# Hand-over from the projection phase to the attention phase: constant loads issued early, store waits moved later, and the window load's bounds dropped

A Trainium2 kernel in raw Bass, reviewed for correctness before it was run.

## The reference

~~~python
import numpy as np
import jax
import jax.numpy as jnp
def _softmax(x, axis=-1):
    return jax.nn.softmax(x, axis=axis)
def _gelu(x):
    return jax.nn.gelu(x, approximate=True)
def _silu(x):
    return jax.nn.silu(x)
def _sigmoid(x):
    return jax.nn.sigmoid(x)
def _layernorm(x, axis=-1, eps=1e-05):
    m = jnp.mean(x, axis=axis, keepdims=True)
    v = jnp.var(x, axis=axis, keepdims=True)
    return (x - m) / jnp.sqrt(v + eps)
def _scatter_add(tgt, idx, src, axis=0):
    return tgt.at[idx].add(src)
def _segment_sum(src, seg, n):
    return jax.ops.segment_sum(src, seg, n)
kernel_name = 'mk_xattn_ffn_d1_seqx_r8_b92c80'
def setup_inputs(seed: int=0):
    np.random.seed(seed)
    _w = jnp.asarray
    def _rec_inputs():
        import jax
        import jax.numpy as jnp
        _rk = jax.random.key(seed)
        x = 7.22e-05 + 1 * jax.random.normal(jax.random.fold_in(_rk, 1), (64, 64, 256), jnp.float32)
        _lenS = 64 - jax.random.randint(jax.random.fold_in(_rk, 7), (64,), 0, max(1, 64 // 4) + 1, jnp.int32)
        _lenS2 = 64 - jax.random.randint(jax.random.fold_in(_rk, 8), (64,), 0, max(1, 64 // 4) + 1, jnp.int32)
        _ctx_2048P = jax.random.normal(jax.random.fold_in(_rk, 11), (64, 16, 256), jnp.float32)
        _ctx_2048c = jax.random.dirichlet(jax.random.fold_in(_rk, 511), 0.3 * jnp.ones((16,), jnp.float32), (64, 64))
        _ctx_2048t = jnp.einsum('bsk,bkd->bsd', _ctx_2048c, _ctx_2048P)
        _ctx_2048t = _ctx_2048t * jax.lax.rsqrt(jnp.mean(jnp.square(_ctx_2048t)) + 1e-12) * 0.953939
        ctx_2048 = 4.13588e-05 + 0.999923 * (_ctx_2048t + 0.3 * jax.random.normal(jax.random.fold_in(_rk, 611), (64, 64, 256), jnp.float32))
        return (x, ctx_2048)
    x, ctx_2048 = _rec_inputs()
    def _L0_xattn_setup():
        import jax, jax.numpy as jnp
        import numpy as np
        import math
        EMBED = 256
        HEADS = 32
        GROUPS = 8
        GROUP_HEADS = HEADS // GROUPS
        HEAD_DIM = EMBED // HEADS
        B, S = (4, 128)
        key = jax.random.key(seed)
        ks = jax.random.split(key, 8)
        sc = 0.02
        return {'q': jax.random.normal(ks[0], (B, S, EMBED), jnp.float32), 'k': jax.random.normal(ks[1], (B, S, EMBED), jnp.float32), 'v': jax.random.normal(ks[2], (B, S, EMBED), jnp.float32), 'Wq': jax.random.normal(ks[3], (EMBED, EMBED), jnp.float32) * sc, 'Wk': jax.random.normal(ks[4], (GROUPS * HEAD_DIM, EMBED), jnp.float32) * sc, 'Wv': jax.random.normal(ks[5], (GROUPS * HEAD_DIM, EMBED), jnp.float32) * sc, 'Wfc': jax.random.normal(ks[6], (EMBED, EMBED), jnp.float32) * sc, 'bfc': jnp.zeros((EMBED,), jnp.float32)}
    _L0_xattn_all = _L0_xattn_setup()
    _L0_xattn_in = {k: v for k, v in _L0_xattn_all.items() if k in ('Wq', 'Wk', 'Wv', 'Wfc', 'bfc')}
    del _L0_xattn_all
    def _L0_ffn_setup():
        import jax, jax.numpy as jnp
        import numpy as np
        from jax import lax
        TOP_K = 2
        N_EXPERTS = 8
        key = jax.random.key(seed)
        ks = jax.random.split(key, 7)
        B, S, H, I, E = (4, 256, 256, 176, N_EXPERTS)
        s_h = 1.0 / np.sqrt(H)
        s_i = 1.0 / np.sqrt(I)
        return {'hidden_states': jax.random.normal(ks[0], (B, S, H), jnp.float32), 'gate_w': jax.random.normal(ks[1], (E, H), jnp.float32) * s_h, 'w1': jax.random.normal(ks[2], (E, H, 2 * I), jnp.float32) * s_h, 'w2': jax.random.normal(ks[3], (E, I, H), jnp.float32) * s_i, 'sw1': jax.random.normal(ks[4], (I, H), jnp.float32) * s_h, 'sw2': jax.random.normal(ks[5], (I, H), jnp.float32) * s_h, 'sw3': jax.random.normal(ks[6], (H, I), jnp.float32) * s_i}
    _L0_ffn_all = _L0_ffn_setup()
    _L0_ffn_in = {k: v for k, v in _L0_ffn_all.items() if k in ('gate_w', 'w1', 'w2', 'sw1', 'sw2', 'sw3')}
    del _L0_ffn_all
    return {'x': x, 'ctx_2048': ctx_2048, 'L0_xattn_Wq': _L0_xattn_in['Wq'], 'L0_xattn_Wk': _L0_xattn_in['Wk'], 'L0_xattn_Wv': _L0_xattn_in['Wv'], 'L0_xattn_Wfc': _L0_xattn_in['Wfc'], 'L0_xattn_bfc': _L0_xattn_in['bfc'], 'L0_ffn_gate_w': _L0_ffn_in['gate_w'], 'L0_ffn_w1': _L0_ffn_in['w1'], 'L0_ffn_w2': _L0_ffn_in['w2'], 'L0_ffn_sw1': _L0_ffn_in['sw1'], 'L0_ffn_sw2': _L0_ffn_in['sw2'], 'L0_ffn_sw3': _L0_ffn_in['sw3']}
def reference(x, ctx_2048, L0_xattn_Wq, L0_xattn_Wk, L0_xattn_Wv, L0_xattn_Wfc, L0_xattn_bfc, L0_ffn_gate_w, L0_ffn_w1, L0_ffn_w2, L0_ffn_sw1, L0_ffn_sw2, L0_ffn_sw3):
    import jax
    import jax.numpy as jnp
    def _L0_xattn_ref(q, k, v, Wq, Wk, Wv, Wfc, bfc):
        import jax, jax.numpy as jnp
        import numpy as np
        import math
        EMBED = 256
        HEADS = 32
        GROUPS = 8
        GROUP_HEADS = HEADS // GROUPS
        HEAD_DIM = EMBED // HEADS
        B, S = (4, 128)
        N, S_, _ = q.shape
        qh = (q @ Wq.T).reshape(N, S_, HEADS, HEAD_DIM).transpose(0, 2, 1, 3)
        kh = (k @ Wk.T).reshape(N, S_, GROUPS, HEAD_DIM).transpose(0, 2, 1, 3)
        vh = (v @ Wv.T).reshape(N, S_, GROUPS, HEAD_DIM).transpose(0, 2, 1, 3)
        kh = jnp.repeat(kh, GROUP_HEADS, axis=1)
        vh = jnp.repeat(vh, GROUP_HEADS, axis=1)
        score = jnp.einsum('bhqd,bhkd->bhqk', qh, kh) / math.sqrt(HEAD_DIM)
        attn = jax.nn.softmax(score, axis=-1)
        out = jnp.einsum('bhqk,bhkd->bhqd', attn, vh)
        out = out.transpose(0, 2, 1, 3).reshape(N, S_, EMBED)
        return out @ Wfc.T + bfc
    def _L0_ffn_ref(hidden_states, gate_w, w1, w2, sw1, sw2, sw3):
        import jax, jax.numpy as jnp
        import numpy as np
        from jax import lax
        TOP_K = 2
        N_EXPERTS = 8
        B, S, H = hidden_states.shape
        x = hidden_states.reshape(-1, H)
        T = x.shape[0]
        logits = jnp.einsum('th,eh->te', x.astype(jnp.float32), gate_w.astype(jnp.float32))
        scores = jax.nn.softmax(logits, axis=-1)
        topk_w, topk_idx = lax.top_k(scores, TOP_K)
        topk_w = topk_w / (topk_w.sum(-1, keepdims=True) + 1e-20)
        topk_w = topk_w.astype(hidden_states.dtype)
        cw = jnp.zeros((T, N_EXPERTS), hidden_states.dtype).at[jnp.arange(T)[:, None], topk_idx].add(topk_w)
        def body(acc, ew):
            w1e, w2e, cwe = ew
            h = x @ w1e
            g, u = jnp.split(h, 2, axis=-1)
            y = jax.nn.silu(g) * u @ w2e
            return (acc + cwe[:, None] * y, None)
        moe, _ = lax.scan(body, jnp.zeros_like(x), (w1, w2, cw.T))
        moe = moe.reshape(B, S, H)
        shared = jnp.einsum('bsi,hi->bsh', jax.nn.silu(jnp.einsum('bsh,ih->bsi', hidden_states, sw1)) * jnp.einsum('bsh,ih->bsi', hidden_states, sw2), sw3)
        return moe + shared
    x = x + _L0_xattn_ref(_layernorm(x, axis=-1), ctx_2048, ctx_2048, L0_xattn_Wq, L0_xattn_Wk, L0_xattn_Wv, L0_xattn_Wfc, L0_xattn_bfc)
    x = x + _L0_ffn_ref(_layernorm(x, axis=-1), L0_ffn_gate_w, L0_ffn_w1, L0_ffn_w2, L0_ffn_sw1, L0_ffn_sw2, L0_ffn_sw3)
    return x
_drawn_inputs = setup_inputs
def setup_inputs(seed=0):
    import zlib
    import numpy as np
    out = dict(_drawn_inputs(seed))
    spreads = {'L0_xattn_bfc': (0.0, 0.1)}
    factors = {'L0_xattn_Wq': 4.81, 'L0_xattn_Wk': 5.024}
    for name, (base, spread) in spreads.items():
        noise = np.random.default_rng([zlib.crc32(name.encode()), seed]).standard_normal(out[name].shape)
        drawn = base * np.exp(spread * noise) if base else spread * noise
        out[name] = jnp.asarray(drawn.astype(out[name].dtype))
    for name, factor in factors.items():
        out[name] = (out[name] * factor).astype(out[name].dtype)
    return out
~~~

## The kernel before

This version passed the check below.

Parts that the change does not touch are left out, as marked.

~~~python
import math
from contextlib import ExitStack
import concourse.bass as bass
from concourse import mybir
F32 = mybir.dt.float32
BF16 = mybir.dt.bfloat16
I32 = mybir.dt.int32
U32 = mybir.dt.uint32
ALU = mybir.AluOpType
ACT = mybir.ActivationFunctionType
AX = mybir.AxisListType
P = 128
BATCH, SEQ, EMBED = 64, 64, 256
TOKENS = BATCH * SEQ
TILES = TOKENS // P
HALVES = EMBED // P
HEADS, GROUPS, HEAD_DIM = 32, 8, 8
KV = GROUPS * HEAD_DIM
CHUNK_TILES = 4
CHUNK = CHUNK_TILES * P
CHUNKS = TOKENS // CHUNK
RUN = CHUNK_TILES * SEQ
SCALE = 1.0 / math.sqrt(HEAD_DIM)
EPS = 1e-5
Q_PART = (0, 0, 0, 1, 1, 2)
K_PART = (0, 1, 2, 0, 1, 0)
UNITS = 4
HP = HEADS // 2
EXPERTS, INNER, TOP_K = 8, 176, 2
INNER_B = INNER - P
def run_slots(eng, total, first, period, slot):
    turns = (total - first) // period
    while turns > 0 and first + turns * period > total - 1:
        turns -= 1
    if turns < 2:
        return 0
    for s in range(first):
        slot(s, 0)
    if turns > 0:
        with eng.Fori(0, turns) as r:
            for i in range(period):
                slot(first + i, r)
    return first + turns * period
def held(eng, value):
    return value if isinstance(value, int) else eng.to_reg(value)
class Sizes:
    pass
def load_operands(sp, io, keep, c, b):
    q_op, k_op, qkv_in = keep.q_op, keep.k_op, keep.qkv_in
    for a in range(2):
        for n in range(len(Q_PART)):
            rows = slice(64 * a + HEAD_DIM * n, 64 * a + HEAD_DIM * (n + 1))
            sp.dma_start(k_op[b][rows, :, a, :],
                         io.k_dram[K_PART[n] * KV:(K_PART[n] + 1) * KV, bass.ds(c, 1),
                                   a * RUN:(a + 1) * RUN]
                         .rearrange("(g d) c n -> d g (c n)", d=HEAD_DIM)).then_inc(qkv_in[b], 16)
            sp.dma_start(q_op[b][rows, :, :],
                         io.q_dram[Q_PART[n] * EMBED:(Q_PART[n] + 1) * EMBED, bass.ds(c, 1),
                                   a * RUN:(a + 1) * RUN]
                         .rearrange("(h d) c n -> d h (c n)", d=HEAD_DIM)).then_inc(qkv_in[b], 16)
def project_phase(nc, ctx0, io, keep):
    with ExitStack() as ctx:
        def sb(name, shape, dt):
            return ctx.enter_context(nc.sbuf_tensor(name, shape, dt))
        def psum(name, shape, dt):
            return ctx.enter_context(nc.psum_tensor(name, shape, dt))
        def sem(name):
            return ctx.enter_context(nc.semaphore(name))
# ... lines 69 to 81 left out
        k_parts = sb("k_parts", [KV, 2, 3, CHUNK], BF16)
        k_rest = sb("k_rest", [KV, CHUNK], F32)
        v_t = sb("v_t", [P, 2, CHUNK], F32)
        xt_ps = [psum(f"xt_ps{i}", [P, CHUNK], F32) for i in range(HALVES)]
        q_ps = [psum(f"q_ps{i}", [P, CHUNK], F32) for i in range(HALVES)]
        kv_ps = psum("kv_ps", [P, CHUNK], F32)
        v_ps = psum("v_ps", [P, CHUNK_TILES, KV], F32)
        weights_in = sem("weights_in")
        x_in, ctx_in = [sem(f"x_in{b}") for b in range(2)], [sem(f"ctx_in{b}") for b in range(2)]
        stats_done, stats_ready, eps_added, rstd_ready, half_set = (
            sem("stats_done"), sem("stats_ready"), sem("eps_added"), sem("rstd_ready"), sem("half_set"))
        xn_ready, xt_done, xt_ready = sem("xn_ready"), sem("xt_done"), sem("xt_ready")
        q_done, kv_done, vt_done = sem("q_done"), sem("kv_done"), sem("vt_done")
        q1_ready, q_rest_ready, q2_ready, q3_ready = (
            sem("q1_ready"), sem("q_rest_ready"), sem("q2_ready"), sem("q3_ready"))
        k1_ready, k_rest_ready, k2_ready, k3_ready = (
            sem("k1_ready"), sem("k_rest_ready"), sem("k2_ready"), sem("k3_ready"))
        v_t_ready, v_ready = sem("v_t_ready"), sem("v_ready")
        blocks_set, bias_added = sem("blocks_set"), sem("bias_added")
        zeros_set = sem("zeros_set")
        stored = [sem(f"stored{b}") for b in range(2)]
        STORED = 2 * 16
        block = ctx.enter_context(nc.Block())
        @block.sync
        def _(sp):
            def load_x(k, c, b):
                if k >= 2:
                    sp.wait_ge(stats_ready, CHUNK_TILES * (c - 1))
                sp.dma_start(x_sb[:, bass.ds(c * CHUNK_TILES, CHUNK_TILES), :],
                             io.x[bass.ds(c * CHUNK, CHUNK), :].rearrange("(i p) f -> p i f", p=P)
                             ).then_inc(x_in[b], 16)
            def load_context(k, c, b):
                if k >= 2:
                    sp.wait_ge(kv_done, c - 1)
                sp.dma_start(ctx_t[:, b], io.ctx_t[bass.ds(c * P, P)]).then_inc(ctx_in[b], 16)
            def store(c, b):
                sp.wait_ge(q3_ready, HALVES * (c + 1))
                sp.dma_start(io.q_dram[:, bass.ds(c, 1)].rearrange("(t p) c n -> p t (c n)", p=P),
                             q_parts[:, b].rearrange("p t h n -> p (t h) n")).then_inc(stored[b], 16)
                sp.wait_ge(k3_ready, c + 1)
                sp.dma_start(io.k_dram[:, bass.ds(c, 1)].rearrange("(t p) c n -> p t (c n)", p=KV),
                             k_parts[:, b]).then_inc(stored[b], 16)
            def slot(k, r):
                s = k + 2 * r
                if k == 0:
                    load_x(0, 0, 0)
                if k <= CHUNKS - 2:
                    load_x(k + 1, s + 1, (k + 1) % 2)
                if k == 0:
                    sp.dma_start(ident[:], io.ident).then_inc(weights_in, 16)
                    sp.dma_start(wq[:], io.wq).then_inc(weights_in, 16)
                if k >= 3:
                    if k == CHUNKS - 1:
                        sp.wait_ge(stored[(k - 3) % 2], STORED * ((k - 3) // 2))
                    store(s - 3, (k - 3) % 2)
                if k <= CHUNKS - 1:
                    load_context(k, s, k % 2)
                if k == 0:
                    sp.dma_start(wkv[:], io.wkv).then_inc(weights_in, 16)
                    sp.dma_start(bias_sb[:], io.bias.partition_broadcast(P)).then_inc(weights_in, 16)
                    sp.dma_start(blank_rows[:], io.blank_rows).then_inc(weights_in, 16)
                if k == CHUNKS - 1:
                    sp.wait_ge(zeros_set, 4)
                    load_operands(sp, io, keep, 0, 0)
            for s in range(run_slots(sp, CHUNKS, 3, 2, slot), CHUNKS + 3):
                slot(s, 0)
            for b in range(2):
                sp.wait_ge(stored[b], STORED * (CHUNKS // 2))
        @block.gpsimd
        def _(pool):
            nc.gpsimd.memset(minus_half[:], -0.5).then_inc(half_set, 1)
            pool.wait_ge(half_set, 1)
            def reciprocal_deviation(c):
                b = c % 2
                pool.wait_ge(stats_ready, CHUNK_TILES * (c + 1))
                if c >= 2:
                    pool.wait_ge(xn_ready, CHUNK_TILES * (c - 1))
                nc.gpsimd.tensor_scalar(var_eps[:, b], mean_var[:, b, :, 1], EPS, None, ALU.add
                                        ).then_inc(eps_added, 1)
                pool.wait_ge(eps_added, c + 1)
                nc.gpsimd.tensor_tensor(rstd[:, b], var_eps[:, b], minus_half[:], ALU.pow
                                        ).then_inc(rstd_ready, 1)
            def add_bias(c):
                pool.wait_ge(xn_ready, CHUNK_TILES * (c + 1))
                tiles = slice(c * CHUNK_TILES, (c + 1) * CHUNK_TILES)
                nc.gpsimd.tensor_tensor(x_sb[:, tiles, :], x_sb[:, tiles, :],
                                        bias_sb[:].unsqueeze(1).to_broadcast([P, CHUNK_TILES, EMBED]), ALU.add
                                        ).then_inc(bias_added, 1)
            for c in range(CHUNKS + 2):
# ... lines 171 to 178 left out
                if c == len(keep.zeroed):
                    pool.wait_ge(zeros_set, c)
                    pool.wait_ge(bias_added, c - 1)
                    for a in range(2):
                        if a == 1:
                            pool.wait_ge(blocks_set, len(keep.v_op))
                        rows = slice(a * SEQ, (a + 1) * SEQ)
                        for v_op in keep.v_op:
                            ones = v_op[rows, :, :, 16 * a + 8:16 * a + 16].rearrange("p i g d -> p (i g) d")
# ... lines 188 to 192 left out
        def _(dve):
            def moments(k, c, b, turn):
                dve.wait_ge(x_in[b], 16 * (turn + 1))
                for i in range(CHUNK_TILES):
                    nc.vector.bn_stats(stats[:, b, i, :], x_sb[:, bass.ds(c * CHUNK_TILES + i, 1), :]
                                       ).then_inc(stats_done, 1)
                for i in range(CHUNK_TILES):
# ... lines 200 to 203 left out
            def normalise(k, c, b):
# ... lines 205 to 207 left out
                for i in range(CHUNK_TILES):
                    nc.vector.tensor_scalar(xn[:, b, i, :], x_sb[:, bass.ds(c * CHUNK_TILES + i, 1), :],
                                            mean_var[:, b, i, 0:1], rstd[:, b, i:i + 1],
                                            ALU.subtract, ALU.mult).then_inc(xn_ready, 1)
# ... lines 212 to 230 left out
            def keep_values(c):
                dve.wait_ge(vt_done, c + 1)
                nc.vector.tensor_copy(keep.v_all[:, bass.ds(c * CHUNK_TILES, CHUNK_TILES), :], v_ps[:]
                                      ).then_inc(v_ready, 1)
            def slot(k, r):
# ... lines 236 to 249 left out
        def _(act):
# ... lines 251 to 259 left out
            def split_large(k, c, b, turn):
                if k >= 2:
                    act.wait_ge(stored[b], STORED * turn)
                for h in range(HALVES):
                    act.wait_ge(q_done, HALVES * c + h + 1)
# ... lines 265 to 324 left out
            def slot(k, r):
                s = k + 2 * r
                if k <= CHUNKS - 1:
                    transpose_x(k, s, k % 2)
                if 1 <= k <= CHUNKS:
                    project(k - 1, s - 1, (k - 1) % 2, (k - 1) // 2 + r)
                if k >= 2:
                    transpose_v(k - 2, s - 2, k % 2)
            for s in range(run_slots(pe, CHUNKS, 3, 2, slot), CHUNKS + 2):
                slot(s, 0)
def attention_phase(nc, ctx0, io, keep):
    with ExitStack() as ctx:
        def sb(name, shape, dt):
            return ctx.enter_context(nc.sbuf_tensor(name, shape, dt))
        def psum(name, shape, dt):
            return ctx.enter_context(nc.psum_tensor(name, shape, dt))
        def sem(name):
            return ctx.enter_context(nc.semaphore(name))
        x_sb, ident = keep.x_sb, keep.ident
        q_op, k_op = keep.q_op, keep.k_op
        v_op, qkv_in, v_placed = keep.v_op, keep.qkv_in, sem("v_placed")
        w_out = sb("w_out", [P, 2, EMBED], F32)
        select = sb("select", [SEQ, HP, P], BF16)
        ident_b = sb("ident_b", [P, P], BF16)
        row_max = sb("row_max", [P, 2, 2 * HP], F32)
        minus_max = sb("minus_max", [P, 2, 2, 2 * HP], BF16)
        max_t = sb("max_t", [SEQ, 2, P], BF16)
        probs = sb("probs", [P, UNITS, 512], F32)
        pv_sb = sb("pv_sb", [P, 512], F32)
        recip = sb("recip", [P, 2 * HP], F32)
        heads_out = sb("heads_out", [P, 2, P], F32)
        heads_t = sb("heads_t", [P, 2, 2, SEQ], F32)
        score_ps = [psum(f"score_ps{b}", [P, 512], F32) for b in range(2)]
        shift_ps = [psum(f"shift_ps{b}", [P, 512], F32) for b in range(2)]
        pv_ps = psum("pv_ps", [P, 512], F32)
        nat_ps = psum("nat_ps", [P, 512], F32)
        misc_ps = psum("misc_ps", [P, 512], F32)
        max_ps = misc_ps[:].bitcast(BF16)[0:SEQ, 0:P]
        back_ps = misc_ps[:, 0:2 * P]
        out_ps = psum("out_ps", [P, EMBED], F32)
        xn_all = keep.xn_all
        moments = sb("a_moments", [P, 2, 6], F32)
        mean_var = sb("a_mean_var", [P, 2, 2], F32)
        var_eps, rstd = sb("a_var_eps", [P, 2], F32), sb("a_rstd", [P, 2], F32)
        minus_half = sb("a_minus_half", [P, 1], F32)
        centred = sb("centred", [P, 2, EMBED], F32)
        consts_in, identb_ready = sem("consts_in"), sem("identb_ready")
        half_set, moments_done, mean_ready, eps_ready = (
            sem("a_half_set"), sem("a_moments_done"), sem("a_mean_ready"), sem("a_eps_ready"))
        rstd_ready, centred_ready, xn_ready = sem("a_rstd_ready"), sem("a_centred_ready"), sem("a_xn_ready")
        scores_done, max_ready, hi_ready, minus_ready = (
            sem("scores_done"), sem("max_ready"), sem("hi_ready"), sem("minus_ready"))
        max_t_done, max_t_ready = sem("max_t_done"), sem("max_t_ready")
        shifted_done, probs_ready = sem("shifted_done"), sem("probs_ready")
        pv_done, pv_ready = sem("pv_done"), sem("pv_ready")
        nat_done, recip_ready, heads_ready = sem("nat_done"), sem("recip_ready"), sem("heads_ready")
        back_done, heads_t_ready = sem("back_done"), sem("heads_t_ready")
        out_done, x_ready = sem("out_done"), sem("x_ready")
        LOADS = 2 * (2 * len(Q_PART))
        PERIOD = 2 * CHUNK_TILES
        block = ctx.enter_context(nc.Block())
        @block.sync
        def _(sp):
            sp.dma_start(select[:], io.select).then_inc(consts_in, 16)
            sp.dma_start(w_out[:], io.wfc).then_inc(consts_in, 16)
            load_operands(sp, io, keep, 1, 1)
            sp.wait_ge(keep.blank_set, 1)
            for src, dst in keep.prefetch:
                sp.dma_start(dst, src).then_inc(keep.prefetched, 16)
            with sp.Fori(1, CHUNKS // 2) as r:
                for b in range(2):
                    sp.wait_ge(pv_done, CHUNK_TILES * (2 * r + b - 1))
                    load_operands(sp, io, keep, 2 * r + b, b)
            sp.wait_ge(keep.prefetched, 16 * len(keep.prefetch))
        @block.gpsimd
        def _(pool):
            nc.gpsimd.memset(minus_half[:], -0.5).then_inc(half_set, 1)
            pool.wait_ge(half_set, 1)
            def normalise(k, r):
                p, b = k + 2 * r, k % 2
                now, before = held(pool, p + 1), held(pool, p - 1)
                pool.wait_ge(half_set, 1)
                pool.wait_ge(mean_ready, now)
                if k >= 2:
                    pool.wait_ge(xn_ready, before)
                nc.gpsimd.tensor_scalar(var_eps[:, b:b + 1], mean_var[:, b, 1:2], EPS, None, ALU.add
                                        ).then_inc(eps_ready, 1)
                nc.gpsimd.tensor_tensor(centred[:, b:b + 1, :], x_sb[:, bass.ds(p, 1), :],
                                        mean_var[:, b:b + 1, 0:1].to_broadcast([P, 1, EMBED]), ALU.subtract
                                        ).then_inc(centred_ready, 1)
# ... lines 415 to 422 left out
                pool.wait_ge(centred_ready, now)
                nc.gpsimd.tensor_tensor(xn_all[:, bass.ds(p, 1), 0:EMBED], centred[:, b:b + 1, :],
                                        rstd[:, b:b + 1].unsqueeze(2).to_broadcast([P, 1, EMBED]), ALU.mult
                                        ).then_inc(xn_ready, 1)
# ... lines 427 to 429 left out
        def _(pe):
            pe.wait_ge(consts_in, 32)
            pe.wait_ge(identb_ready, 1)
            def scores(k, p, us, kc, turn):
                b, i = kc
# ... lines 435 to 446 left out
            def transpose_max(k, p):
                tile, before = held(pe, p + 1), held(pe, p - 1)
                pe.wait_ge(identb_ready, 1)
                pe.wait_ge(minus_ready, tile)
                if k >= 2:
# ... lines 452 to 454 left out
            def shifted(k, p, u, kc):
# ... lines 456 to 460 left out
                for g in (2 * u, 2 * u + 1):
# ... lines 462 to 465 left out
                    for j in range(2):
                        last = nc.tensor.matmul(out[:, j * P:(j + 1) * P], select[:, 2 * g + j, :],
                                                max_t[:, k % 2, :], start=False, stop=(j == 1))
                last.then_inc(shifted_done, 1)
# ... lines 470 to 498 left out
            def project_out(k, p):
# ... lines 500 to 502 left out
                for jj in range(2):
                    last = nc.tensor.matmul(out_ps[:], heads_t[:, jj].rearrange("p a q -> p (a q)"),
                                            w_out[:, jj], start=(jj == 0), stop=(jj == 1))
                last.then_inc(out_done, 1)
            def slot(k, r):
# ... lines 508 to 574 left out
        def _(dve):
            dve.wait_ge(consts_in, 32)
            nc.vector.tensor_copy(ident_b[:], ident[:]).then_inc(identb_ready, 1)
            def place_values(k, c, b, used):
                if k >= CHUNK_TILES:
                    dve.wait_ge(pv_done, used)
                tiles = bass.ds(c * CHUNK_TILES, CHUNK_TILES)
                for a in range(2):
                    rows = slice(a * SEQ, (a + 1) * SEQ)
                    last = nc.vector.tensor_copy(
                        v_op[b][rows, :, :, 16 * a:16 * a + 8],
                        keep.v_all[rows, tiles, :].rearrange("p i (g d) -> p i g d", g=GROUPS))
                last.then_inc(v_placed, 1)
            def maxima(k, p, us):
                for u in us:
# ... lines 590 to 592 left out
                    nc.vector.reduce_max(row_max[:, k % 2, 8 * u:8 * u + 8],
                                         score_ps[u % 2][:].rearrange("p (n t) -> p n t", t=SEQ), AX.X
                                         ).then_inc(max_ready, 1)
            def negate_maxima(k, p):
# ... lines 597 to 610 left out
            def normalise(k, p):
# ... lines 612 to 619 left out
                nc.vector.tensor_tensor(
                    heads_out[:].rearrange("p a (n d) -> p n a d", d=HEAD_DIM),
                    nat_ps[:].rearrange("p (n a m) -> p n a m", a=2, m=16)[:, :, :, 0:8],
                    recip[:].rearrange("p (n a) -> p n a", a=2).unsqueeze(3).to_broadcast([P, HP, 2, HEAD_DIM]),
                    ALU.mult).then_inc(heads_ready, 1)
            def add_residual(k, p):
                dve.wait_ge(out_done, p + 1)
                nc.vector.tensor_tensor(x_sb[:, bass.ds(p, 1), :], out_ps[:].unsqueeze(1),
                                        x_sb[:, bass.ds(p, 1), :], ALU.add).then_inc(x_ready, 1)
            def take_moments(k, p):
                dve.wait_ge(x_ready, p + 1)
                if k >= 2:
                    dve.wait_ge(mean_ready, p - 1)
                nc.vector.bn_stats(moments[:, k % 2], x_sb[:, bass.ds(p, 1), :]).then_inc(moments_done, 1)
            def take_mean(k, p):
                now, before = held(dve, p + 1), held(dve, p - 1)
                dve.wait_ge(identb_ready, 1)
                dve.wait_ge(moments_done, now)
                if k >= 2:
# ... lines 639 to 665 left out
MAX_TILES = TOKENS * TOP_K // P + EXPERTS - 1
SHARED = EXPERTS
WINDOW, WINDOW_FIRST = 7, 4
WINDOWS = len(range(WINDOW_FIRST, MAX_TILES - WINDOW + 1, 4))
ROW = EMBED + 1
WAYS = 4
EARLY = 8
SHARED_FIRST = 24
def routing_phase(nc, ctx0, io, keep):
    with ExitStack() as ctx:
        def sb(name, shape, dt):
            return ctx.enter_context(nc.sbuf_tensor(name, shape, dt))
        def psum(name, shape, dt):
            return ctx.enter_context(nc.psum_tensor(name, shape, dt))
        def sem(name):
            return ctx.enter_context(nc.semaphore(name))
        x_sb, ident, xn_all = keep.x_sb, keep.ident, keep.xn_all
        NE = TILES * EXPERTS
# ... lines 684 to 694 left out
        PAD = TILES // 2
# ... lines 696 to 712 left out
        step, exp_done, mask_ready, ranked = sem("r_step"), sem("r_exp_done"), sem("r_mask_ready"), sem("r_ranked")
        block = ctx.enter_context(nc.Block())
        @block.sync
        def _(sp):
# ... lines 717 to 720 left out
        def _(pool):
# ... lines 722 to 729 left out
            for t in range(EARLY):
                nc.gpsimd.indirect_dma_start(
                    io.sorted_x, bass.IndirectOffsetOnAxis(ap=keep.row[:, 0, t:t + 1], axis=0),
                    xn_all[:, t, :], None).then_inc(keep.sorted_in, 16)
        @block.scalar
# ... lines 735 to 799 left out
        def _(dve):
            def copy_logits(c):
                dve.wait_ge(logit_done, c + 1)
                nc.vector.tensor_copy(logits[:, bass.ds(c * CHUNK_TILES, CHUNK_TILES), :], logit_ps[:]
                                      ).then_inc(logit_ready, 1)
            for c in range(CHUNKS):
# ... lines 806 to 843 left out
            LEFT = EXPERTS // 2
# ... lines 845 to 870 left out
            then(nc.vector.tensor_copy(keep.tile_expert[:], of_tile_sum[:]))
            then(nc.vector.tensor_copy(window_sum[:], of_tile_sum[:, WINDOW_FIRST:MAX_TILES - WINDOW + 1:4]))
            for n in range(1, WINDOW):
                then(nc.vector.scalar_tensor_tensor(
                    window_sum[:], of_tile_sum[:, WINDOW_FIRST + n:MAX_TILES - WINDOW + 1 + n:4],
                    float(EXPERTS ** n), window_sum[:], ALU.mult, ALU.add))
            then(nc.vector.tensor_copy(keep.windows[:], window_sum[:]))
def ffn_phase(nc, ctx0, io, keep):
    with ExitStack() as ctx:
        def sb(name, shape, dt):
            return ctx.enter_context(nc.sbuf_tensor(name, shape, dt))
        def psum(name, shape, dt):
            return ctx.enter_context(nc.psum_tensor(name, shape, dt))
        def sem(name):
            return ctx.enter_context(nc.semaphore(name))
# ... lines 886 to 905 left out
        GROUP = 4
# ... lines 907 to 909 left out
        ITEMS = TILES + MAX_TILES
        COMBINE_LAG = 4
        EXPERT_END = SHARED_FIRST + MAX_TILES
# ... lines 913 to 916 left out
        def pipeline(eng, stages, ahead=None, straight=None):
# ... lines 918 to 938 left out
            for s in range(ITEMS, ITEMS + lag):
                slot(s, 0)
        block = ctx.enter_context(nc.Block())
        @block.sync
        def _(sp):
            def load(k, r):
# ... lines 945 to 950 left out
                if is_sorted(k):
                    if k == SHARED_FIRST:
                        sp.wait_ge(sorted_in, 16 * TOP_K * TILES)
                    sp.dma_start(x_in[way][:], io.sorted_x[bass.ds((k - SHARED_FIRST + WAYS * r) * P, P), :]
                                 ).then_inc(x_loaded[way], 16)
                else:
                    sp.dma_start(x_in[way][:, 0:EMBED].unsqueeze(1), xn_all[:, bass.ds(tile_of(k, r), 1), 0:EMBED]
                                 ).then_inc(x_loaded[way], 16)
            pipeline(sp, [load])
# ... lines 960 to 965 left out
        def _(pool):
            for n in range(TOP_K):
# ... lines 968 to 972 left out
                for t in range(EARLY if n == 0 else 0, TILES):
                    nc.gpsimd.indirect_dma_start(
                        io.sorted_x, bass.IndirectOffsetOnAxis(ap=keep.row[:, n, t:t + 1], axis=0),
                        xn_all[:, t, :], None).then_inc(sorted_in, 16)
            def scatter(k, r):
                if is_sorted(k):
# ... lines 979 to 981 left out
                    nc.gpsimd.indirect_dma_start(
                        io.token_y, bass.IndirectOffsetOnAxis(ap=y_rows[k % WAYS][:], axis=0),
                        y_sb[k % WAYS][:], None).then_inc(y_stored[k % WAYS], 16)
            pipeline(pool, [scatter])
            for way in range(WAYS):
                pool.wait_ge(y_stored[way], 16 * len(range(way, MAX_TILES, WAYS)))
            for g in range(TILES // GROUP):
                tiles = slice(g * GROUP, (g + 1) * GROUP)
                pool.dma_start(chosen[:, tiles].rearrange("p t n f -> p t (n f)"),
                               io.token_y[0:TOP_K * TOKENS, :].rearrange("(t p n) f -> p t (n f)", p=P, n=TOP_K)
                               [:, tiles, :]).then_inc(returned[g], 16)
        @block.tensor
        def _(pe):
            def transpose_x(k, r):
                b, way = k % 2, k % WAYS
                pe.wait_ge(x_loaded[way], 16 * (k // WAYS + 1 + r))
                if k >= 2:
                    pe.wait_ge(xt_ready, k + WAYS * r - 1)
                for h in range(HALVES):
                    last = nc.tensor.transpose(xt_ps[b][:, h], x_in[way][:, h * P:(h + 1) * P], ident[:])
                last.then_inc(xt_done, 1)
            experts = {}
            def find_experts(k, r, slots):
                window = None if slots == 1 else pe.value_load(
                    keep.windows[0:1, bass.ds(r, 1)], min_val=0, max_val=EXPERTS ** WINDOW - 1)
                for n, item in enumerate(range(k - 3, k + slots - 1)):
                    if not is_sorted(item):
                        experts[item] = slice(SHARED, SHARED + 1)
                    elif window is not None:
                        experts[item] = bass.ds(pe.snap((window >> (3 * n)) & (EXPERTS - 1),
                                                        min_val=0, max_val=EXPERTS - 1), 1)
                    elif slots == 1 and r == 0 and item not in fresh:
                        fresh.add(item)
                        experts[item] = bass.ds(pe.value_load(
                            keep.tile_expert[0:1, item - SHARED_FIRST:item - SHARED_FIRST + 1],
                            min_val=0, max_val=EXPERTS - 1), 1)
            fresh = set()
            def up(k, r):
                b, e = k % 2, experts[k]
                pe.wait_ge(xt_ready, k + WAYS * r + 1)
                if k >= 2:
                    pe.wait_ge(act_ready, k + WAYS * r - 1)
                for h in range(HALVES):
                    last = nc.tensor.matmul(up_ps[b][:], x_t[b][:, h], w_up[:, h, e, :],
                                            start=(h == 0), stop=(h == HALVES - 1))
# ... lines 1027 to 1067 left out
        def _(dve):
# ... lines 1069 to 1086 left out
            def output(k, r):
# ... lines 1088 to 1091 left out
                else:
                    t = bass.ds(tile_of(k, r), 1)
                    nc.vector.tensor_tensor(x_sb[:, t, :], y_ps[b][:].unsqueeze(1), x_sb[:, t, :], ALU.add
                                            ).then_inc(y_ready, 1)
# ... lines 1096 to 1118 left out
def cross_attention_experts(nc, io):
    with ExitStack() as ctx:
        def sb(scope, name, shape, dt):
            return scope.enter_context(nc.sbuf_tensor(name, shape, dt))
        def scratch(name, shape, dt):
            return nc.dram_tensor(name, shape, dt, kind="Internal").ap()
        io.q_dram = scratch("q_dram", [3 * EMBED, CHUNKS, CHUNK], BF16)
        io.k_dram = scratch("k_dram", [3 * KV, CHUNKS, CHUNK], BF16)
        io.sorted_x = scratch("sorted_x", [MAX_TILES * P, ROW], F32)
        io.token_y = scratch("token_y", [TOP_K * TOKENS + WAYS * P, EMBED], F32)
        keep = Sizes()
        keep.x_sb = sb(ctx, "x_sb", [P, TILES, EMBED], F32)
        keep.ident = sb(ctx, "ident", [P, P], F32)
        keep.xn_all = sb(ctx, "xn_all", [P, TILES, ROW], F32)
        keep.gate = sb(ctx, "gate", [P, HALVES, EXPERTS], F32)
        keep.before = sb(ctx, "before", [P, P], BF16)
        keep.expert_iota = sb(ctx, "expert_iota", [P, EXPERTS], F32)
        keep.tile_iota = sb(ctx, "tile_iota", [1, MAX_TILES], F32)
        keep.token_rows = sb(ctx, "token_rows", [P, TOP_K, TILES], I32)
        keep.prefetched = ctx.enter_context(nc.semaphore("prefetched"))
        with ExitStack() as attention:
            keep.bias_sb = sb(attention, "bias_sb", [P, EMBED], F32)
            keep.q_op = [sb(attention, f"q_op{b}", [P, HEADS, RUN], BF16) for b in range(2)]
            keep.k_op = [sb(attention, f"k_op{b}", [P, GROUPS, 2, RUN], BF16) for b in range(2)]
            keep.v_op = [sb(attention, f"v_op{b}", [P, CHUNK_TILES, GROUPS, 32], F32) for b in range(2)]
            keep.v_all = sb(attention, "v_all", [P, TILES, KV], F32)
            keep.qkv_in = [ctx.enter_context(nc.semaphore(f"qkv_in{b}")) for b in range(2)]
            keep.blank = sb(attention, "blank", [P, WAYS, ROW], F32)
            keep.blank_set = ctx.enter_context(nc.semaphore("blank_set"))
            keep.zeroed = [op[:].rearrange("p h n -> p (h n)") for op in keep.q_op]
            keep.zeroed += [op[:].rearrange("p g a n -> p (g a n)") for op in keep.k_op]
            keep.zeroed += [op[:].rearrange("p i g m -> p (i g m)").bitcast(BF16) for op in keep.v_op]
            keep.zeroed.append(keep.blank[:].rearrange("p w f -> p (w f)").bitcast(BF16))
            keep.prefetch = [(io.gate, keep.gate[:]), (io.before, keep.before[:]),
                             (io.expert_iota, keep.expert_iota[:]), (io.tile_iota, keep.tile_iota[:]),
                             (io.token_rows, keep.token_rows[:])]
            for t in range(0, MAX_TILES, WAYS):
                n = min(WAYS, MAX_TILES - t)
                keep.prefetch.append((keep.blank[:, 0:n, :],
                                      io.sorted_x[t * P:(t + n) * P, :].rearrange("(t p) f -> p t f", p=P)))
            project_phase(nc, ctx, io, keep)
            attention_phase(nc, ctx, io, keep)
        keep.w_up = sb(ctx, "w_up", [P, HALVES, EXPERTS + 1, 2 * INNER], F32)
        keep.w_down = sb(ctx, "w_down", [P, EXPERTS + 1, EMBED], F32)
        keep.w_down_b = sb(ctx, "w_down_b", [INNER_B, EXPERTS + 1, EMBED], F32)
        keep.row = sb(ctx, "row", [P, TOP_K, TILES], I32)
        keep.weight = sb(ctx, "weight", [P, TOP_K, TILES], F32)
        keep.windows = sb(ctx, "windows", [1, WINDOWS], I32)
        keep.tile_expert = sb(ctx, "tile_expert", [1, MAX_TILES], I32)
        keep.rows_set = ctx.enter_context(nc.semaphore("rows_set"))
        keep.sorted_in = ctx.enter_context(nc.semaphore("sorted_in"))
        routing_phase(nc, ctx, io, keep)
        ffn_phase(nc, ctx, io, keep)
def kernel(**inputs):
# ... lines 1173 to 1178 left out
    def at(name):
        return _np.asarray(inputs[name])
    pairs = (CHUNKS, CHUNK_TILES, 2, SEQ, HALVES, P)
    w1 = at("L0_ffn_w1").reshape(EXPERTS, HALVES, P, 2 * INNER).transpose(2, 1, 0, 3)
    shared_up = rows_first(_np.concatenate([at("L0_ffn_sw1"), at("L0_ffn_sw2")]), 2 * INNER)
    w_down = _np.concatenate([at("L0_ffn_w2"), at("L0_ffn_sw3").T[None]]).transpose(1, 0, 2)
    token = _np.arange(P)
    row = _np.arange(SEQ)
    select = _np.zeros((SEQ, HP, 2, SEQ), _np.uint16)
    select[row, (row % 32) // 2, row % 2] = 0x3F80
    arrays = {
        "in_x": at("x").reshape(TOKENS, EMBED),
# ... lines 1191 to 1200 left out
        "in_ident": _np.eye(P, dtype=_np.float32),
        "in_select": select.reshape(SEQ, HP, P),
        "in_before": _np.where(token[:, None] < token[None], 0x3F80, 0).astype(_np.uint16),
        "in_expert_iota": _np.tile(_np.arange(EXPERTS, dtype=_np.float32), (P, 1)),
# ... lines 1205 to 1212 left out
    for name in arrays:
        arrays[name] = a = _np.ascontiguousarray(arrays[name])
        access[name] = nc.dram_tensor(name, a.shape, _mybir.dt.from_np(a.dtype), kind="ExternalInput").ap()
    io.x, io.ctx_t, io.wq, io.wkv = access["in_x"], access["in_ctx_t"], access["in_wq"], access["in_wkv"]
    io.wfc, io.bias, io.gate = access["in_wfc"], access["in_bias"], access["in_gate"]
    io.w_up, io.w_down, io.w_down_b = access["in_w_up"], access["in_w_down"], access["in_w_down_b"]
    io.ident, io.select, io.before = access["in_ident"], access["in_select"].bitcast(BF16), access["in_before"].bitcast(BF16)
    io.token_rows, io.blank_rows = access["in_token_rows"], access["in_blank_rows"]
    io.expert_iota, io.tile_iota = access["in_expert_iota"], access["in_tile_iota"]
    io.out = nc.dram_tensor("out", (TOKENS, EMBED), F32, kind="ExternalOutput").ap()
    cross_attention_experts(nc, io)
    r = _run(nc, [arrays], core_ids=[0])
    return r.results[0]["out"].reshape(BATCH, SEQ, EMBED)
~~~

## The change

The change shortens the seam between the projection and attention phases. The `select` and `w_out` constants move to the longer-lived scope and are loaded near the end of the projection's sync stream, so attention finds them already in SBUF. The final waits on the q and k stores leave the projection block and become waits on the kept `stored` semaphores, placed just before the operand loads that need them. The load of the packed expert window also drops its explicit value bounds.

~~~diff
--- before.py
+++ after.py
@@ -42,8 +42,9 @@
                 slot(first + i, r)
     return first + turns * period
 def held(eng, value):
     return value if isinstance(value, int) else eng.to_reg(value)
+STORED = 2 * 16
 class Sizes:
     pass
 def load_operands(sp, io, keep, c, b):
     q_op, k_op, qkv_in = keep.q_op, keep.k_op, keep.qkv_in
@@ -98,10 +99,9 @@
             sem("k1_ready"), sem("k_rest_ready"), sem("k2_ready"), sem("k3_ready"))
         v_t_ready, v_ready = sem("v_t_ready"), sem("v_ready")
         blocks_set, bias_added = sem("blocks_set"), sem("bias_added")
         zeros_set = sem("zeros_set")
-        stored = [sem(f"stored{b}") for b in range(2)]
-        STORED = 2 * 16
+        stored = keep.stored
         block = ctx.enter_context(nc.Block())
         @block.sync
         def _(sp):
             def load_x(k, c, b):
@@ -139,15 +139,16 @@
                 if k == 0:
                     sp.dma_start(wkv[:], io.wkv).then_inc(weights_in, 16)
                     sp.dma_start(bias_sb[:], io.bias.partition_broadcast(P)).then_inc(weights_in, 16)
                     sp.dma_start(blank_rows[:], io.blank_rows).then_inc(weights_in, 16)
+                if k == CHUNKS - 2:
+                    sp.dma_start(keep.select[:], io.select).then_inc(keep.consts_in, 16)
+                    sp.dma_start(keep.w_out[:], io.wfc).then_inc(keep.consts_in, 16)
                 if k == CHUNKS - 1:
                     sp.wait_ge(zeros_set, 4)
                     load_operands(sp, io, keep, 0, 0)
             for s in range(run_slots(sp, CHUNKS, 3, 2, slot), CHUNKS + 3):
                 slot(s, 0)
-            for b in range(2):
-                sp.wait_ge(stored[b], STORED * (CHUNKS // 2))
         @block.gpsimd
         def _(pool):
             nc.gpsimd.memset(minus_half[:], -0.5).then_inc(half_set, 1)
             pool.wait_ge(half_set, 1)
@@ -341,11 +342,10 @@
         def sem(name):
             return ctx.enter_context(nc.semaphore(name))
         x_sb, ident = keep.x_sb, keep.ident
         q_op, k_op = keep.q_op, keep.k_op
+        w_out, select = keep.w_out, keep.select
         v_op, qkv_in, v_placed = keep.v_op, keep.qkv_in, sem("v_placed")
-        w_out = sb("w_out", [P, 2, EMBED], F32)
-        select = sb("select", [SEQ, HP, P], BF16)
         ident_b = sb("ident_b", [P, P], BF16)
         row_max = sb("row_max", [P, 2, 2 * HP], F32)
         minus_max = sb("minus_max", [P, 2, 2, 2 * HP], BF16)
         max_t = sb("max_t", [SEQ, 2, P], BF16)
@@ -367,9 +367,9 @@
         mean_var = sb("a_mean_var", [P, 2, 2], F32)
         var_eps, rstd = sb("a_var_eps", [P, 2], F32), sb("a_rstd", [P, 2], F32)
         minus_half = sb("a_minus_half", [P, 1], F32)
         centred = sb("centred", [P, 2, EMBED], F32)
-        consts_in, identb_ready = sem("consts_in"), sem("identb_ready")
+        consts_in, identb_ready = keep.consts_in, sem("identb_ready")
         half_set, moments_done, mean_ready, eps_ready = (
             sem("a_half_set"), sem("a_moments_done"), sem("a_mean_ready"), sem("a_eps_ready"))
         rstd_ready, centred_ready, xn_ready = sem("a_rstd_ready"), sem("a_centred_ready"), sem("a_xn_ready")
         scores_done, max_ready, hi_ready, minus_ready = (
@@ -384,11 +384,11 @@
         PERIOD = 2 * CHUNK_TILES
         block = ctx.enter_context(nc.Block())
         @block.sync
         def _(sp):
-            sp.dma_start(select[:], io.select).then_inc(consts_in, 16)
-            sp.dma_start(w_out[:], io.wfc).then_inc(consts_in, 16)
+            sp.wait_ge(keep.stored[1], STORED * (CHUNKS // 2))
             load_operands(sp, io, keep, 1, 1)
+            sp.wait_ge(keep.stored[0], STORED * (CHUNKS // 2))
             sp.wait_ge(keep.blank_set, 1)
             for src, dst in keep.prefetch:
                 sp.dma_start(dst, src).then_inc(keep.prefetched, 16)
             with sp.Fori(1, CHUNKS // 2) as r:
@@ -1002,9 +1002,9 @@
                 last.then_inc(xt_done, 1)
             experts = {}
             def find_experts(k, r, slots):
                 window = None if slots == 1 else pe.value_load(
-                    keep.windows[0:1, bass.ds(r, 1)], min_val=0, max_val=EXPERTS ** WINDOW - 1)
+                    keep.windows[0:1, bass.ds(r, 1)])
                 for n, item in enumerate(range(k - 3, k + slots - 1)):
                     if not is_sorted(item):
                         experts[item] = slice(SHARED, SHARED + 1)
                     elif window is not None:
@@ -1140,8 +1140,12 @@
             keep.bias_sb = sb(attention, "bias_sb", [P, EMBED], F32)
             keep.q_op = [sb(attention, f"q_op{b}", [P, HEADS, RUN], BF16) for b in range(2)]
             keep.k_op = [sb(attention, f"k_op{b}", [P, GROUPS, 2, RUN], BF16) for b in range(2)]
             keep.v_op = [sb(attention, f"v_op{b}", [P, CHUNK_TILES, GROUPS, 32], F32) for b in range(2)]
+            keep.select = sb(attention, "select", [SEQ, HP, P], BF16)
+            keep.w_out = sb(attention, "w_out", [P, HALVES, EMBED], F32)
+            keep.consts_in = ctx.enter_context(nc.semaphore("consts_in"))
+            keep.stored = [ctx.enter_context(nc.semaphore(f"stored{b}")) for b in range(2)]
             keep.v_all = sb(attention, "v_all", [P, TILES, KV], F32)
             keep.qkv_in = [ctx.enter_context(nc.semaphore(f"qkv_in{b}")) for b in range(2)]
             keep.blank = sb(attention, "blank", [P, WAYS, ROW], F32)
             keep.blank_set = ctx.enter_context(nc.semaphore("blank_set"))
~~~

## The check

The check is the build for the chip, then a run in the instruction-level simulator with its race detector on. The run must end, and the outputs must be finite and agree with the reference within bounds. The ways it can end:

A. it passes
B. a data race: two accesses to the same memory (SBUF, PSUM or DRAM) that nothing orders, a PSUM bank conflict among them
C. a semaphore race: a wait that different increments can meet, or an increment or clear that is not ordered with a wait and can change what the wait sees
D. deadlock or hang: instructions wait on each other for ever, whether the build finds the cycle, the simulator stops, or the run times out
E. NaN or inf turns up in an output or on the way
F. wrong values: finite, but they differ from the reference by more than the check allows
G. a read of memory that was never written or still holds another tile's data, or an access out of bounds
H. the build refuses the kernel: no space, an operand or instruction that the hardware rules do not allow, or a check of the builder such as low-precision accumulation
I. the chip stops the program with an error

## The review, before the run

**Trips of the projection's sync stream.** `TOKENS` is 4096 and `CHUNK` is 512, so `CHUNKS` is 8. The stream calls `run_slots(sp, CHUNKS, 3, 2, slot)`.
- `turns = (8 - 3) // 2 = 2`. The `while` test is 3 + 4 > 7, which is false, so `turns` stays 2.
- The prologue traces `slot(0, 0)`, `slot(1, 0)` and `slot(2, 0)`.
- The `Fori(0, 2)` body is traced once, as `slot(3, r)` and `slot(4, r)`.
- The function returns 7, and the tail traces `slot(7, 0)` to `slot(10, 0)`.

The Python value `k` therefore takes 0, 1, 2, 3, 4, 7, 8, 9 and 10. Steps 5 and 6 exist only as `k = 3` and `k = 4` with `r = 1`.

The new guard is `if k == CHUNKS - 2`, that is `k == 6`. No trace call has that value, so neither constant load is emitted. The neighbouring guards do work. `k == CHUNKS - 1` is 7, a tail slot. `k <= CHUNKS - 2` is a range that covers the loop slots.

**`consts_in`.** Its only increments are the two `then_inc(keep.consts_in, 16)` under that guard, because the attention block's two loads were deleted. The count stays 0. Attention's tensor stream opens with `pe.wait_ge(consts_in, 32)` and its vector stream with `dve.wait_ge(consts_in, 32)`. Neither can pass.

`identb_ready`, the scores, `pv_done` and `mean_ready` all follow from those two engines. SP then stops in its loop at `sp.wait_ge(pv_done, ...)`, and the pool stops at `mean_ready`. The Trainium skill's "Debugging Trainium Hangs" lists unsatisfiable semaphore waits as a cause of a kernel-level hang. The unwritten `select` and `w_out` are never read, since their readers sit behind the wait, so no NaN appears first.

**`stored` counts.** Each store adds 32 and each parity has four stores, so the total is 128 = `STORED * (CHUNKS // 2)`.
- `load_operands(0, 0)` in slot 7 comes after `stored[0] >= 64`, which covers chunks 0 and 2. This is safe.
- `load_operands(1, 1)` waits for all of `stored[1]`. Later loads also come after `stored[0]`. The DRAM read-after-write is ordered.
- The semaphores are now kept in `ctx`, so late increments cannot land in a reused semaphore.

**Reuse of projection SBUF.** This is the second suspicion. `q_parts` and `k_parts` leave scope while the stores of chunks 6 and 7 may still be reading them, and only SP now waits for those stores. Attention scratch comes to about 16 KiB from the start of the freed region. Whether it reaches the store sources depends on allocation lines not shown. The vector and tensor engines are stopped before they write anything there. The only early write is the pool's 4-byte `memset(minus_half[:], -0.5)`, near offset 13.5 KiB. A race there is possible but unlikely to come first.

**SBUF space.** The projection now also holds `select` (4 KiB per partition) and `w_out` (2 KiB). Kept tensors take about 140 KiB, and an estimate of projection scratch brings the total to about 195 KiB. That is under the roughly 208 KiB usable on trn2 in the Trainium skill's "SBUF — State Buffer". Attention's total does not change.

**Shapes.** `HALVES` is 2, so `w_out` keeps its shape. `select` is identical.

**`value_load` without bounds.** The packed value is below 8^7. Each expert is masked with `EXPERTS - 1` and snapped to 0..7, so the values and later slices stay the same. A builder refusal over the missing range is a small risk.

**Numerics.** No arithmetic changes.

The place that deserves least trust is `if k == CHUNKS - 2` in the sync `slot`, which names a step that the rolled loop absorbs.

A 2%, B 4%, C 1%, D 87%, E 0.5%, F 0.5%, G 1%, H 3.5%, I 0.5%

Forecast: D.

## The result

The version deadlocked.

~~~text
DeadlockException: Deadlock detected!
simulate(): machine quiescent with 24 timeline(s) still parked — deadlock:
  core 0 I-1159: parked on SemWait { wait: SyncWait { sync_type: semaphore, id: 140, ant_name: Some("a_mean_ready"), wait_mode: sem_ge_imm, wait_value: Some(1), wait_reg: None }, receive_overhead_ns: 35 }
  core 0 I-1160: parked on DeviceAcquire { device: Engine { engine: Pool, component: WAIT_STAGE }, role: OTHER, parts: DeviceParts { mask: 65535, mode: 0 } }
  core 0 I-1162: parked on DeviceAcquire { device: Engine { engine: Pool, component: WAIT_STAGE }, role: OTHER, parts: DeviceParts { mask: 65535, mode: 0 } }
  core 0 I-1272: parked on SemWait { wait: SyncWait { sync_type: semaphore, id: 101, ant_name: Some("consts_in"), wait_mode: sem_ge_imm, wait_value: Some(32), wait_reg: None }, receive_overhead_ns: 12 }
  core 0 I-2712: parked on SemWait { wait: SyncWait { sync_type: semaphore, id: 151, ant_name: Some("shifted_done"), wait_mode: sem_ge_imm, wait_value: Some(1), wait_reg: None }, receive_overhead_ns: 8 }
  core 0 I-2714: parked on DeviceAcquire { device: Engine { engine: Activation, component: WAIT_STAGE }, role: OTHER, parts: DeviceParts { mask: 65535, mode: 0 } }
  core 0 I-2716: parked on DeviceAcquire { device: Engine { engine: Activation, component: WAIT_STAGE }, role: OTHER, parts: DeviceParts { mask: 65535, mode: 0 } }
  core 0 I-2718: parked on DeviceAcquire { device: Engine { engine: Activation, component: WAIT_STAGE }, role: OTHER, parts: DeviceParts { mask: 65535, mode: 0 } }
  core 0 I-2720: parked on DeviceAcquire { device: Engine { engine: Activation, component: WAIT_STAGE }, role: OTHER, parts: DeviceParts { mask: 65535, mode: 0 } }
  core 0 I-2722: parked on DeviceAcquire { device: Engine { engine: Activation, component: WAIT_STAGE }, role: OTHER, parts: DeviceParts { mask: 65535, mode: 0 } }
  core 0 I-3060: parked on SemWait { wait: SyncWait { sync_type: semaphore, id: 101, ant_name: Some("consts_in"), wait_mode: sem_ge_imm, wait_value: Some(32), wait_reg: None }, receive_overhead_ns: 7 }
  core 0 I-3061: parked on DeviceAcquire { device: Engine { engine: DVE, component: WAIT_STAGE }, role: OTHER, parts: DeviceParts { mask: 65535, mode: 0 } }
  core 0 I-3062: parked on DeviceAcquire { device: Engine { engine: DVE, component: WAIT_STAGE }, role: OTHER, parts: DeviceParts { mask: 65535, mode: 0 } }
  core 0 I-3064: parked on DeviceAcquire { device: Engine { engine: DVE, component: WAIT_STAGE }, role: OTHER, parts: DeviceParts { mask: 65535, mode: 0 } }
[cut]
~~~

## The repair

A later version passed the same check. Against the failing version:

~~~diff
--- before.py
+++ after.py
@@ -134,19 +134,19 @@
                     if k == CHUNKS - 1:
                         sp.wait_ge(stored[(k - 3) % 2], STORED * ((k - 3) // 2))
                     store(s - 3, (k - 3) % 2)
                 if k <= CHUNKS - 1:
                     load_context(k, s, k % 2)
                 if k == 0:
                     sp.dma_start(wkv[:], io.wkv).then_inc(weights_in, 16)
                     sp.dma_start(bias_sb[:], io.bias.partition_broadcast(P)).then_inc(weights_in, 16)
                     sp.dma_start(blank_rows[:], io.blank_rows).then_inc(weights_in, 16)
-                if k == CHUNKS - 2:
+                if k == CHUNKS - 1:
                     sp.dma_start(keep.select[:], io.select).then_inc(keep.consts_in, 16)
                     sp.dma_start(keep.w_out[:], io.wfc).then_inc(keep.consts_in, 16)
                 if k == CHUNKS - 1:
                     sp.wait_ge(zeros_set, 4)
                     load_operands(sp, io, keep, 0, 0)
             for s in range(run_slots(sp, CHUNKS, 3, 2, slot), CHUNKS + 3):
                 slot(s, 0)
         @block.gpsimd
         def _(pool):
~~~

## Why

The fault is the guard on the moved loads in the projection's sync `slot`: `if k == CHUNKS - 2:`. In that function `k` is the value at trace time, and the step of the machine is `s = k + 2 * r`. The guard tests `k`, so it must match a value with which `slot` is called.

`CHUNKS` is 4096 / 512 = 8, and the call is `run_slots(sp, CHUNKS, 3, 2, slot)`. Inside it `turns = (8 - 3) // 2 = 2`. The `while` test compares 3 + 4 = 7 with 7 and does not reduce it. The function traces `k` = 0, 1, 2, then `k` = 3 and 4 once each inside `eng.Fori(0, turns)`, and returns 7. The tail `range(7, 11)` traces 7, 8, 9 and 10.

Step 6 does happen, as `k = 4` with `r = 1`, but `k` is never 6. The two `dma_start` calls under the guard are therefore never emitted.

Those two calls hold the only increments of `consts_in`, 16 each. The change had also deleted the attention block's own two loads. In code order the missing increments belong to the projection block's sync stream, which comes first. The waiters are `pe.wait_ge(consts_in, 32)` and `dve.wait_ge(consts_in, 32)`, at the head of the attention block's tensor and vector streams. This is not a cycle: no instruction exists that could raise the count, so both engines wait at 0 for 32.

The message agrees. Two instructions are parked on `consts_in` with wait value 32, I-1272 and I-3060. I-3061 waits for the DVE wait stage directly after I-3060, so I-3060 is taken to be the vector engine's wait and I-1272 the tensor engine's.

The other parked waits in the printed part of the list are consequences. `shifted_done` is raised by the tensor engine in `shifted`, and the queued Activation instructions stand behind I-2712. `a_mean_ready` >= 1 is the pool's `pool.wait_ge(mean_ready, now)` for tile 0. Its mean follows from the vector engine's moments, which follow from the residual add and from `out_done` on the tensor engine.

The repair changes one line, `k == CHUNKS - 2` to `k == CHUNKS - 1`. The value 7 is a tail slot, traced exactly once, so both loads are emitted once and `consts_in` reaches 32. That cures the fault: `select` and `w_out` are now loaded, and both waits keep their value. Moving the guard to 3 or 4 would have put the loads in the loop body and issued them twice (not run).

The other parts of the change have nothing to do with the deadlock and stand unchanged in the passing version. They are the kept `stored` semaphores with their later waits, the move of `select` and `w_out` to the longer scope, and `value_load` without bounds. The passing run also answers the review's second suspicion, attention scratch over the stores' sources, as far as the race detector goes.

The tool's list is cut, so where the sync engine stood is not shown. `sp.wait_ge(pv_done, ...)` is the likely place.

## On a chip

It would hang on a chip too: the two DMAs are not in the program, so nothing ever raises `consts_in` to 32 and the tensor and vector engines never pass their first attention wait. This rests on the code and on the Trainium skill's "Debugging Trainium Hangs", which gives unsatisfiable semaphore waits as one cause of a kernel-level hang; no chip run is shown.

## The review in hindsight

The review was right, and the step that decided it was listing the values of `k` actually traced: "0, 1, 2, 3, 4, 7, 8, 9 and 10". It then set `k == 6` against that list and counted the increments of `consts_in` as 0 against 32. It also predicted that the pool would stop at `mean_ready`, which the message shows.

Two statements went further than the evidence. "SP then stops in its loop at `sp.wait_ge(pv_done, ...)`" is plausible, but the printed part of the message does not show the sync engine.

"The only early write is the pool's 4-byte `memset(minus_half[:], -0.5)`" was said of streams that are partly left out, the scalar engine's among them. Neither affects the forecast. The SBUF-reuse suspicion was left open at a small chance, and only the passing run of the later version closed it, as far as the race detector goes.

## What to carry to other kernels

When a step function is traced through a helper that rolls its middle steps into a hardware loop, an equality guard on the trace-time index fires only for indices that are traced. List them from the helper's arithmetic before placing a one-time action: a prologue or tail index emits it once, and an index in the loop body runs it on every trip, and a rolled-away index emits nothing, which raised no build error here. When a load is moved, recount the increments of its semaphore as emitted instructions, each multiplied by its trips, and compare them with every wait.
